# A change to a kernel

A Trainium2 kernel in Tile for eight cores. Each change is traced through the code before it is run; then its result is given, and at the end why.

## The inputs

From the reference program:

~~~python
kernel_name = 'mk_adaln_d1_jaxref_r2_c5599c'
~~~

The reference program's inputs, by name, type and shape, before any split over the cores:

~~~text
L0_attn_u: bfloat16 [4, 2048, 512]
L0_attn_W_omega: bfloat16 [64, 512]
L0_attn_b_omega: bfloat16 [64]
L0_attn_W_zeta: bfloat16 [64, 512]
L0_attn_b_zeta: bfloat16 [64]
L0_attn_W_B: bfloat16 [128, 512]
L0_attn_b_B: bfloat16 [128]
L0_attn_C: bfloat16 [512, 128]
L0_attn_D_mat: bfloat16 [512, 512]
L0_ffn_W_r: bfloat16 [512, 512]
L0_ffn_W_k: bfloat16 [512, 512]
L0_ffn_W_v: bfloat16 [512, 512]
L0_ffn_mu_r: bfloat16 [512]
L0_ffn_mu_k: bfloat16 [512]
L0_c: bfloat16 [4, 512]
L0_wmod: bfloat16 [512, 3072]
~~~

## The kernel

This version passes the check below. Lines that stand in the diff are not repeated here, as marked.

~~~python
# ... lines 1 to 9 stand in the diff
AF = mybir.ActivationFunctionType
ALU = mybir.AluOpType
ET = mybir.EngineType
POS = [0, 4, 2, 6, 1, 5, 3, 7]
# ... lines 14 to 436 stand in the diff
~~~

## The check

Each version is built for the chip and then run in the instruction-level simulator with its race detector on. The run must end, and the outputs must be finite and agree with the reference within bounds. A version can fail by a data race, a semaphore race, a deadlock, NaN or inf, wrong values, a read of memory that it has not written, or a refusal by the build. The simulator fills memory that was never written with NaN and refuses most reads of bytes that still belong to an earlier tile. Tile gives a tile its slot at its first write; tiles of one tag take their slots in the order in which the code first writes them, while other ready work may be reordered; a deadlock over slots is found when the kernel is built.

## Change 1, to the kernel above

~~~diff
--- before.py
+++ after.py
@@ -1,9 +1,10 @@
+import contextlib
 import numpy as np
 import concourse.bass as bass
 import concourse.tile as tile
 from concourse import mybir
 from concourse.libnrt import PhysicalAddress
-from concourse.replica_groups import logical_to_physical_core_id, get_cc_xor_peer_info
+from concourse.replica_groups import logical_to_physical_core_id
 from concourse.kernels.custom_comms.operand import get_peer_info
 BF = mybir.dt.bfloat16
 F32 = mybir.dt.float32
@@ -14,423 +15,438 @@
 INV = [POS.index(j) for j in range(8)]
 GROUP = [list(range(8))]
 def input_shard_spec():
-    return {"L0_c": (("core_a", "core_b"), None)}
-def peer(arm, rank):
+    return {
+        "L0_c": (("core_a", "core_b"), None),
+        "L0_attn_u": (("core_a", "core_b"), "hbm", None),
+    }
+def physical(arm, rank):
     base = arm.logical - arm.logical % 8
-    phys = logical_to_physical_core_id(base + rank, arm.node_id_4)
-    return get_peer_info(arm.pa, PhysicalAddress.from_phys(phys, node_id=arm.node_id_4))
+    return PhysicalAddress.from_phys(logical_to_physical_core_id(base + rank, arm.node_id_4), node_id=arm.node_id_4)
+def bc(ap, axis, n):
+    sh = list(ap.shape)
+    sh.insert(axis, n)
+    return ap.unsqueeze(axis).to_broadcast(sh)
 def kernel(tc, ins, outs):
     nc = tc.nc
-    pid = nc.partition_id()
-    u = ins["L0_attn_u"][:].rearrange("b t d -> (b t) d")
+    V, A, G, T_ = nc.vector, nc.scalar, nc.gpsimd, nc.tensor
     out = outs[0][:].rearrange("b t d -> (b t) d")
-    ident_np = np.eye(128, dtype=np.float32)
-    tab = np.zeros((8, 128, 16), np.float32)
-    for r in range(8):
-        tab[r, :, 0] = r % 2
-        if r % 2:
-            tab[r, :, 1 + r - 1] = 1.0
-    ident_d = nc.inline_tensor(ident_np, name="ident_tab")
-    tab_d = nc.inline_tensor(tab.reshape(8 * 128, 16), name="rank_tab")
-    import contextlib
+    usl = ins["L0_attn_u"][:].rearrange("b t d -> (b t) d").rearrange("(p j) d -> p j d", j=8)
+    tab = np.zeros((8, 128, 8), np.float32)
+    for r in range(1, 8, 2):
+        tab[r, :, r - 1] = 1.0
+    ident_d = nc.inline_tensor(np.eye(128, dtype=np.float32), name="ident_tab")
+    tab_d = nc.inline_tensor(tab.reshape(8 * 128, 8), name="rank_tab")
     es = contextlib.ExitStack()
     P = es.enter_context(tc.tile_pool(name="sb", bufs=1))
     W = es.enter_context(tc.tile_pool(name="work", bufs=3))
     PS = es.enter_context(tc.tile_pool(name="ps", bufs=1, space=bass.MemoryType.PSUM))
+    recvb = P.tile([128, 7, 8, 512], BF, name="recvb")
+    flat = recvb[:].rearrange("p r j d -> p (r j d)")
+    wmod = flat[:, 0:12288].rearrange("p (k n) -> p k n", k=4)
+    dnat = flat[:, 12288:14336].rearrange("p (k n) -> p k n", k=4)
+    wnat = {nm: flat[:, 14336 + 2048 * i : 16384 + 2048 * i].rearrange("p (k n) -> p k n", k=4) for i, nm in enumerate(("W_r", "W_k", "W_v"))}
+    cnat = flat[:, 20480:20992].rearrange("p (k c m) -> p k c m", k=4, c=2)
+    wp = flat[:, 20992:21504]
+    wb = flat[:, 21504:22016]
+    cdup = flat[:, 22016:23040].rearrange("p (k c a m) -> p k c a m", k=4, c=2, a=2)
     x = P.tile([128, 8, 512], BF, name="x")
-    usl = u[bass.ds(pid * 1024, 1024), :].rearrange("(p j) d -> p j d", j=8)
     identf = P.tile([128, 128], F32, name="identf")
-    rtab = P.tile([128, 16], F32, name="rtab")
-    nc.scalar.dma_start(out=identf[:], in_=ident_d[:, :])
-    for q in range(4):
-        nc.sync.dma_start(out=x[:, 2 * q : 2 * q + 2, :], in_=usl[:, 2 * q : 2 * q + 2, :])
     c4 = P.tile([4, 128], BF, name="c4")
-    nc.scalar.dma_start(out=c4[:], in_=ins["L0_c"][:, :].rearrange("a (k p) -> (a k) p", p=128))
-    wmodA = P.tile([128, 4, 1536], BF, name="wmodA", tag="wm")
+    brow = P.tile([12, 128], BF, name="brow")
+    rtab = P.tile([128, 8], F32, name="rtab")
     wm = ins["L0_wmod"][:, :].rearrange("(k p) n -> p k n", p=128)
-    nc.sync.dma_start(out=wmodA[:, :, 0:1024], in_=wm[:, :, 0:1024])
-    wp = P.tile([128, 512], BF, name="wp")
-    nc.scalar.dma_start(out=wp[0:64, :], in_=ins["L0_attn_W_omega"][:, :])
-    nc.scalar.dma_start(out=wp[64:128, :], in_=ins["L0_attn_W_zeta"][:, :])
-    wb = P.tile([128, 512], BF, name="wb")
-    nc.scalar.dma_start(out=wb[:], in_=ins["L0_attn_W_B"][:, :])
-    xp = P.tile([1, 512], BF, name="xp")
-    nc.scalar.dma_start(out=xp[:], in_=u[bass.ds(pid // 2 * 2048 + pid % 2 * 1023, 1), :])
-    nc.scalar.dma_start(out=rtab[:], in_=tab_d[bass.ds(pid * 128, 128), :])
-    bcol_b = P.tile([128, 4], BF, name="bcol_b")
-    for h in range(2):
-        sl = slice(h * 64, h * 64 + 64)
-        nc.gpsimd.dma_start(out=bcol_b[sl, 0:1], in_=ins["L0_attn_b_omega"][:].unsqueeze(1))
-        nc.gpsimd.dma_start(out=bcol_b[sl, 1:2], in_=ins["L0_attn_b_zeta"][:].unsqueeze(1))
-        nc.gpsimd.dma_start(out=bcol_b[sl, 2:3], in_=ins["L0_attn_b_B"][0:64].unsqueeze(1))
-        nc.gpsimd.dma_start(out=bcol_b[sl, 3:4], in_=ins["L0_attn_b_B"][64:128].unsqueeze(1))
-    mu_b = P.tile([128, 2, 4], BF, name="mu_b")
-    nc.gpsimd.dma_start(out=mu_b[:, 0, :], in_=ins["L0_ffn_mu_r"][:].rearrange("(k p) -> p k", p=128))
-    nc.gpsimd.dma_start(out=mu_b[:, 1, :], in_=ins["L0_ffn_mu_k"][:].rearrange("(k p) -> p k", p=128))
-    nc.sync.dma_start(out=wmodA[:, :, 1024:1536], in_=wm[:, :, 1024:1536])
-    dnat = P.tile([128, 4, 512], BF, name="dnat")
-    nc.sync.dma_start(out=dnat[:], in_=ins["L0_attn_D_mat"][:, :].rearrange("(k p) e -> p k e", p=128))
-    cnat = P.tile([128, 4, 2, 2, 64], BF, name="cnat")
-    cv = ins["L0_attn_C"][:, :].rearrange("(k p) (c m) -> p k c m", p=128, c=2)
-    for dup in range(2):
-        for k in range(4):
-            nc.sync.dma_start(out=cnat[:, k, :, dup, :], in_=cv[:, k])
-    wnat = {}
-    for nm in ("W_r", "W_k", "W_v"):
-        wnat[nm] = P.tile([128, 4, 512], BF, name="nat" + nm)
-        nc.sync.dma_start(out=wnat[nm][:], in_=ins["L0_ffn_" + nm][:, :].rearrange("(k p) e -> p k e", p=128))
+    def nat(nm):
+        return ins[nm][:, :].rearrange("(k p) e -> p k e", p=128)
+    nc.sync.dma_start(out=x[:, 0::4, :], in_=usl[:, 0::4, :])
+    A.dma_start(out=c4[:], in_=ins["L0_c"][:, :].rearrange("a (k p) -> (a k) p", p=128))
+    A.dma_start(out=x[:, 2::4, :], in_=usl[:, 2::4, :])
+    nc.sync.dma_start(out=x[:, 1::4, :], in_=usl[:, 1::4, :])
+    A.dma_start(out=identf[:], in_=ident_d[:, :])
+    nc.sync.dma_start(out=x[:, 3::4, :], in_=usl[:, 3::4, :])
+    nc.sync.dma_start(out=wmod[:, :, 0:1024], in_=wm[:, :, 0:1024])
+    nc.sync.dma_start(out=wp[0:64, :], in_=ins["L0_attn_W_omega"][:, :])
+    nc.sync.dma_start(out=wp[64:128, :], in_=ins["L0_attn_W_zeta"][:, :])
+    nc.sync.dma_start(out=wb[:], in_=ins["L0_attn_W_B"][:, :])
+    nc.sync.dma_start(out=wmod[:, :, 1024:1536], in_=wm[:, :, 1024:1536])
+    nc.sync.dma_start(out=dnat[:], in_=nat("L0_attn_D_mat"))
+    nc.sync.dma_start(out=cnat[:], in_=ins["L0_attn_C"][:, :].rearrange("(k p) (c m) -> p k c m", p=128, c=2))
+    nc.sync.dma_start(out=wnat["W_k"][:], in_=nat("L0_ffn_W_k"))
+    nc.sync.dma_start(out=wnat["W_r"][:], in_=nat("L0_ffn_W_r"))
+    nc.sync.dma_start(out=wmod[:, :, 1536:3072], in_=wm[:, :, 1536:3072])
+    nc.sync.dma_start(out=wnat["W_v"][:], in_=nat("L0_ffn_W_v"))
+    for a in range(2):
+        sl = slice(a * 64, a * 64 + 64)
+        G.dma_start(out=brow[0:1, sl], in_=ins["L0_attn_b_omega"][:].unsqueeze(0))
+        G.dma_start(out=brow[1:2, sl], in_=ins["L0_attn_b_zeta"][:].unsqueeze(0))
+        G.dma_start(out=brow[2:4, sl], in_=ins["L0_attn_b_B"][:].rearrange("(a m) -> a m", a=2))
+    G.dma_start(out=brow[4:8, :], in_=ins["L0_ffn_mu_r"][:].rearrange("(k p) -> k p", p=128))
+    G.dma_start(out=brow[8:12, :], in_=ins["L0_ffn_mu_k"][:].rearrange("(k p) -> k p", p=128))
+    sg = P.tile([4, 128], F32, name="sg")
+    sc = P.tile([4, 128], BF, name="sc")
+    A.activation(sg[:], c4[:], AF.Sigmoid)
+    V.tensor_mul(sc[:], sg[:], c4[:])
     ident = P.tile([128, 128], BF, name="ident")
-    nc.vector.tensor_copy(ident[:], identf[:])
-    bcol = P.tile([128, 4], F32, name="bcol")
-    nc.vector.tensor_copy(bcol[:], bcol_b[:])
-    nc.vector.tensor_scalar(bcol[:, 3:4], bcol[:, 3:4], 100.0, None, ALU.mult)
-    mu = P.tile([128, 2, 4], F32, name="mu")
-    nc.vector.tensor_copy(mu[:], mu_b[:])
-    epst = P.tile([128, 1], F32, name="epst")
-    nc.vector.memset(epst[:], 1e-5)
-    def ln_scale(mv, n, np_, tag):
-        rs = W.tile([np_, n], F32, name="rs" + tag, bufs=4)
-        nm = W.tile([np_, n], F32, name="nm" + tag, bufs=4)
-        nc.scalar.activation(rs[:], mv[:, :, 1], AF.Ln, bias=epst[0:np_])
-        nc.scalar.activation(rs[:], rs[:], AF.Exp, scale=-0.5)
-        nc.vector.scalar_tensor_tensor(nm[:], mv[:, :, 0], -1.0, rs[:], ALU.mult, ALU.mult)
-        return rs, nm
+    V.tensor_copy(ident[:], identf[:])
+    ka = P.tile([128, 3, 2, 64], BF, name="ka")
+    kb = P.tile([128, 3, 2, 64], BF, name="kb")
+    shl = P.tile([64, 192], F32, name="shl")
+    TT_ = P.tile([128, 3, 2, 2, 65], BF, name="TT")
+    for t in (ka, kb):
+        G.memset(t[:, :, :, 0:32], 0.0)
+        G.memset(t[:, 0, 0, 0:32], 1.0)
+        G.memset(t[:, 1, 1, 0:32], 1.0)
+    G.memset(shl[:], 0.0)
+    G.memset(TT_[:, :, :, 1, 64:65], 0.0)
+    ptc = PS.tile([128, 4], BF, name="ptc", tag="small", bufs=1)
+    T_.transpose(ptc[:], sc[:], ident[0:4, 0:4])
+    scT = P.tile([128, 4], BF, name="scT")
+    V.tensor_copy(scT[:], ptc[:])
+    mhalf = P.tile([128, 2], F32, name="mhalf")
+    G.memset(mhalf[:], -0.5)
+    def rstd(dst, var):
+        G.tensor_scalar(dst, var, 1e-5, None, ALU.add)
+        G.tensor_tensor(dst, dst, mhalf[:, 0 : dst.shape[1]], ALU.pow)
     xn = P.tile([128, 8, 512], BF, name="xn", tag="xn")
     mv1 = P.tile([128, 8, 2], F32, name="mv1")
-    for q in range(4):
-        for j in (2 * q, 2 * q + 1):
+    rs1 = P.tile([128, 8], F32, name="rs1")
+    for q in (0, 2, 1, 3):
+        for j in (q, q + 4):
             st = W.tile([128, 6], F32, name="st")
-            nc.vector.bn_stats(st[:], x[:, j, :])
-            nc.vector.bn_aggr(mv1[:, j, :], st[:])
-        rs, nm = ln_scale(mv1[:, 2 * q : 2 * q + 2, :], 2, 128, "a")
-        for i in range(2):
-            nc.vector.tensor_scalar(xn[:, 2 * q + i, :], x[:, 2 * q + i, :], rs[:, i : i + 1], nm[:, i : i + 1], ALU.mult, ALU.add)
-    stp = P.tile([1, 6], F32, name="stp")
-    mvp = P.tile([1, 1, 2], F32, name="mvp")
-    xnp = P.tile([1, 512], BF, name="xnp")
-    nc.vector.bn_stats(stp[:], xp[:])
-    nc.vector.bn_aggr(mvp[:, 0, :], stp[:])
-    rs, nm = ln_scale(mvp[:], 1, 1, "p")
-    nc.vector.tensor_scalar(xnp[:], xp[:], rs[:, 0:1], nm[:, 0:1], ALU.mult, ALU.add)
-    sc = P.tile([4, 128], BF, name="sc")
-    e4 = P.tile([4, 128], F32, name="e4")
-    nc.scalar.activation(e4[:], c4[:], AF.Exp, scale=-1.0)
-    nc.vector.tensor_scalar(e4[:], e4[:], 1.0, None, ALU.add)
-    nc.vector.reciprocal(e4[:], e4[:])
-    nc.vector.tensor_mul(sc[:], e4[:], c4[:])
-    ptc = PS.tile([128, 4], BF, name="ptc", tag="small", bufs=1)
-    nc.tensor.transpose(ptc[:], sc[:], ident[0:4, 0:4])
-    scT = P.tile([128, 4], BF, name="scT")
-    nc.vector.tensor_copy(scT[:], ptc[:])
+            V.bn_stats(st[:], x[:, j, :])
+            V.bn_aggr(mv1[:, j, :], st[:])
+        rstd(rs1[:, q::4], mv1[:, q::4, 1])
+        for j, eng in ((q, V), (q + 4, G)):
+            eng.tensor_scalar(xn[:, j, :], x[:, j, :], mv1[:, j, 0:1], rs1[:, j : j + 1], ALU.subtract, ALU.mult)
     modc = P.tile([128, 6, 4], F32, name="modc")
-    def mod_cols(wt, vs):
+    def mod_cols(vs, eng):
         pm = PS.tile([128, 24], F32, name="pm", tag="small", bufs=1)
         for v in vs:
             for b in range(4):
-                col = v * 4 + b
                 for k in range(4):
-                    nc.tensor.matmul(pm[:, col : col + 1], wt[:, k, (v % 3) * 512 + b * 128 : (v % 3) * 512 + (b + 1) * 128], scT[:, k : k + 1], start=(k == 0), stop=(k == 3))
-        v0, v1 = vs[0], vs[-1] + 1
-        nc.vector.tensor_copy(modc[:, v0:v1, :], pm[:, v0 * 4 : v1 * 4].rearrange("p (a b) -> p a b", b=4))
+                    T_.matmul(pm[:, v * 4 + b : v * 4 + b + 1], wmod[:, k, v * 512 + b * 128 : v * 512 + (b + 1) * 128], scT[:, k : k + 1], start=(k == 0), stop=(k == 3))
+        lo, hi = vs[0], vs[-1] + 1
+        src = pm[:, lo * 4 : hi * 4].rearrange("p (a b) -> p a b", b=4)
+        if eng is A:
+            A.copy(modc[:, lo:hi, :], src)
+        else:
+            eng.tensor_copy(modc[:, lo:hi, :], src)
     def gate(v):
         t = W.tile([128, 4], F32, name="gt")
         m = W.tile([128, 4], F32, name="gm_")
-        nc.vector.tensor_scalar(t[:], modc[:, v, :], 0.0, 2.0, ALU.is_ge, ALU.mult)
-        nc.vector.tensor_scalar(t[:], t[:], -1.0, None, ALU.add)
-        nc.vector.tensor_mul(m[:], modc[:, v, :], t[:])
-        nc.vector.scalar_tensor_tensor(modc[:, v, :], m[:], 0.25, t[:], ALU.max, ALU.mult)
-    mod_cols(wmodA, [0, 1])
-    nc.vector.tensor_scalar(modc[:, 1, :], modc[:, 1, :], 1.0, None, ALU.add)
-    def transpose4(dst, src, parts=128):
+        G.tensor_scalar(t[:], modc[:, v, :], 0.0, 2.0, ALU.is_ge, ALU.mult)
+        G.tensor_scalar(t[:], t[:], -1.0, None, ALU.add)
+        G.tensor_mul(m[:], modc[:, v, :], t[:])
+        G.tensor_scalar(m[:], m[:], 0.25, None, ALU.max)
+        G.tensor_mul(modc[:, v, :], m[:], t[:])
+    mod_cols([0, 1], V)
+    V.tensor_scalar(modc[:, 1, :], modc[:, 1, :], 1.0, None, ALU.add)
+    def transpose4(src):
         pt = PS.tile([128, 512], BF, name="pt", tag="pt", bufs=2)
         for i, s in enumerate(src):
-            nc.tensor.transpose(pt[:, i * 128 : (i + 1) * 128], s, ident[:])
+            T_.transpose(pt[:, i * 128 : (i + 1) * 128], s, ident[:])
         return pt
     wpT = P.tile([128, 4, 128], BF, name="wpT")
     wbT = P.tile([128, 4, 128], BF, name="wbT")
-    pt = transpose4(None, [wp[:, k * 128 : (k + 1) * 128] for k in range(4)])
-    nc.scalar.copy(wpT[:], pt[:].rearrange("p (k d) -> p k d", k=4))
-    pt = transpose4(None, [wb[:, k * 128 : (k + 1) * 128] for k in range(4)])
-    nc.scalar.copy(wbT[:], pt[:].rearrange("p (k d) -> p k d", k=4))
-    hT = P.tile([128, 4, 8, 128], BF, name="hT", tag="hT")
-    hpT = P.tile([128, 4], BF, name="hpT")
+    for src, dst in ((wp, wpT), (wb, wbT)):
+        pt = transpose4([src[:, k * 128 : (k + 1) * 128] for k in range(4)])
+        A.copy(dst[:], pt[:].rearrange("p (k d) -> p k d", k=4))
+    cols = P.tile([128, 12], F32, name="cols")
+    pb = PS.tile([128, 12], BF, name="pb", tag="small", bufs=1)
+    T_.transpose(pb[:], brow[:], ident[0:12, 0:12])
+    V.tensor_copy(cols[:], pb[:])
+    V.tensor_scalar(cols[:, 1:2], cols[:, 1:2], -1.0, None, ALU.mult)
+    V.tensor_scalar(cols[:, 3:4], cols[:, 3:4], 100.0, None, ALU.mult)
+    hT = P.tile([128, 4, 8, 128], BF, name="hT")
+    pj = {}
+    for nm in ("ze", "om", "fz", "fy"):
+        pj[nm] = PS.tile([128, 512], F32, name="p_" + nm, tag="mm", bufs=5)
     for g in range(2):
         for k in range(4):
-            pt = transpose4(None, [xn[:, POS[g * 4 + i], k * 128 : (k + 1) * 128] for i in range(4)])
+            pt = transpose4([xn[:, POS[g * 4 + i], k * 128 : (k + 1) * 128] for i in range(4)])
             dst = hT[:, k, g * 4 : g * 4 + 4, :]
             src = pt[:].rearrange("p (j t) -> p j t", j=4)
-            nc.scalar.activation(dst, src, AF.Identity, bias=modc[:, 0, k : k + 1], scale=modc[:, 1, k : k + 1])
-    pp = PS.tile([128, 8], BF, name="pp", tag="small", bufs=1)
-    for k in range(4):
-        nc.tensor.transpose(pp[:, 2 * k : 2 * k + 1], xnp[:, k * 128 : (k + 1) * 128], ident[0:1, 0:1])
-    hpf = P.tile([128, 4], F32, name="hpf")
-    nc.vector.tensor_mul(hpf[:], pp[:].rearrange("p (k t) -> p k t", t=2)[:, :, 0], modc[:, 1, :])
-    nc.vector.tensor_add(hpT[:], hpf[:], modc[:, 0, :])
-    def proj(wT, lo):
-        ps = PS.tile([128, 512], F32, name="proj", tag="mm", bufs=5)
-        for h in range(2):
+            if k % 2 == 0:
+                A.activation(dst, src, AF.Identity, bias=modc[:, 0, k : k + 1], scale=modc[:, 1, k : k + 1])
+            else:
+                V.tensor_scalar(dst, src, modc[:, 1, k : k + 1], modc[:, 0, k : k + 1], ALU.mult, ALU.add)
+        for nm, wT, lo in (("ze", wpT, 64), ("om", wpT, 0), ("fz", wbT, 0), ("fy", wbT, 64)):
             for k in range(4):
-                nc.tensor.matmul(ps[h * 64 : h * 64 + 64, :], wT[:, k, lo : lo + 64], hT[:, k, :, h * 64 : h * 64 + 64], start=(k == 0), stop=(k == 3))
-        return ps
-    p_om = proj(wpT, 0)
-    p_ze = proj(wpT, 64)
-    p_fz = proj(wbT, 0)
-    p_fy = proj(wbT, 64)
+                for h in range(2):
+                    T_.matmul(pj[nm][h * 64 : h * 64 + 64, g * 256 : g * 256 + 256], wT[:, k, lo : lo + 64], hT[:, k, g * 4 : g * 4 + 4, h * 64 : h * 64 + 64], start=(k == 0), stop=(k == 3), skip_group_check=True)
+    d = P.tile([128, 512], F32, name="d")
     om = P.tile([128, 512], F32, name="om")
-    sv = P.tile([128, 512], F32, name="sv")
-    nc.scalar.activation(om[:], p_om[:], AF.Softplus, bias=bcol[:, 0:1])
-    nc.scalar.activation(sv[:], p_ze[:], AF.Softplus, bias=bcol[:, 1:2])
-    nc.vector.tensor_scalar(om[:], om[:], 1e-4, 100.0, ALU.max, ALU.min)
-    g = P.tile([128, 512], BF, name="g")
+    g = P.tile([128, 512], F32, name="g")
+    s = P.tile([128, 512], F32, name="s")
+    gb = P.tile([128, 512], BF, name="gb")
     gm = P.tile([128, 512], BF, name="gm")
-    lg = P.tile([128, 512], F32, name="lg")
     a = P.tile([128, 512], BF, name="a")
-    nc.scalar.activation(om[:], om[:], AF.Square, scale=0.01)
-    nc.scalar.activation(lg[:], om[:], AF.Ln, bias=1.0)
-    nc.vector.tensor_copy(g[:], om[:])
-    nc.vector.tensor_scalar(gm[:], om[:], -1.0, 1.0, ALU.mult, ALU.add)
-    nc.vector.tensor_add(lg[:], lg[:], sv[:])
-    nc.scalar.activation(a[:], lg[:], AF.Exp, scale=-1.0)
     F = P.tile([128, 2, 512], BF, name="F")
-    nc.vector.tensor_scalar(F[:, 0, :], p_fz[:], bcol[:, 2:3], None, ALU.add)
-    nc.vector.tensor_scalar(F[:, 1, :], p_fy[:], 100.0, bcol[:, 3:4], ALU.mult, ALU.add)
-    mod_cols(wmodA, [2])
-    wmodB = P.tile([128, 4, 1536], BF, name="wmodB", tag="wm")
-    nc.sync.dma_start(out=wmodB[:], in_=wm[:, :, 1536:3072])
+    dum = P.tile([128, 1], F32, name="dum")
+    A.activation(d[:], pj["ze"][:], AF.Sigmoid, bias=cols[:, 1:2], scale=-1.0)
+    A.activation(om[:], pj["om"][:], AF.Softplus, bias=cols[:, 0:1])
+    A.activation(dum[:], om[:, 0:1], AF.Abs_reciprocal_sqrt)
+    V.tensor_scalar(om[:], om[:], 1e-4, 100.0, ALU.max, ALU.min)
+    V.scalar_tensor_tensor(g[:], om[:], 1e-4, om[:], ALU.mult, ALU.mult)
+    A.activation(s[:], g[:], AF.Abs_reciprocal_sqrt, bias=1.0)
+    A.activation(s[:], s[:], AF.Square)
+    G.tensor_copy(gb[:], g[:])
+    G.tensor_scalar(gm[:], g[:], -1.0, 1.0, ALU.mult, ALU.add)
+    V.tensor_scalar(F[:, 0, :], pj["fz"][:], cols[:, 2:3], None, ALU.add)
+    V.tensor_scalar(F[:, 1, :], pj["fy"][:], 100.0, cols[:, 3:4], ALU.mult, ALU.add)
+    V.tensor_mul(a[:], d[:], s[:])
+    def combine(dst, x1, x2, n):
+        pd = P.tile([128, 2, 3, 2, n], BF, name="pd", tag="pd")
+        for k in range(2):
+            V.tensor_mul(pd[:, k], bc(x2[:, k], 1, 3), bc(x1[:, :, k], 2, 2))
+        V.tensor_add(dst, pd[:, 0], pd[:, 1])
+        V.tensor_add(dst[:, 2], dst[:, 2], x2[:, 2])
+    X1 = P.tile([128, 3, 2, 256], BF, name="X1")
+    pr = P.tile([128, 256], BF, name="pr")
+    ta = P.tile([128, 256], BF, name="ta")
+    tb = P.tile([128, 2, 256], BF, name="tb")
+    tg = P.tile([128, 256], BF, name="tg")
+    e, l = slice(0, 256), slice(256, 512)
+    V.tensor_mul(ta[:], gb[:, l], F[:, 1, e])
+    V.tensor_sub(tb[:, 0, :], F[:, 0, e], ta[:])
+    V.tensor_add(tb[:, 1, :], F[:, 0, e], F[:, 1, e])
+    V.scalar_tensor_tensor(tg[:], gb[:, e], -1.0, gb[:, l], ALU.mult, ALU.subtract)
+    V.tensor_mul(pr[:], a[:, e], a[:, l])
+    A.mul(X1[:, 0, 1, :], pr[:], 2.0)
+    V.tensor_mul(tb[:], tb[:], bc(a[:, l], 1, 2))
+    V.tensor_add(X1[:, 2], tb[:], F[:, :, l])
+    V.tensor_mul(X1[:, 0, 0, :], pr[:], gm[:, l])
+    V.tensor_mul(X1[:, 1, 1, :], pr[:], gm[:, e])
+    V.tensor_mul(X1[:, 1, 0, :], tg[:], pr[:])
+    X2 = P.tile([128, 3, 2, 128], BF, name="X2")
+    X3 = P.tile([128, 3, 2, 64], BF, name="X3")
+    combine(X2[:], X1[:, :, :, 0:128], X1[:, :, :, 128:256], 128)
+    combine(X3[:], X2[:, :, :, 0:64], X2[:, :, :, 64:128], 64)
+    combine(ka[:, :, :, 32:64], X3[:, :, :, 0:64:2], X3[:, :, :, 1:64:2], 32)
+    fin, nxt = ka, kb
+    for sh in (1, 2, 4, 8, 16):
+        combine(nxt[:, :, :, 32:64], fin[:, :, :, 32 - sh : 64 - sh], fin[:, :, :, 32:64], 32)
+        fin, nxt = nxt, fin
+    topf = P.tile([128, 6], F32, name="topf")
+    V.tensor_copy(topf[:], fin[:, :, :, 63].rearrange("p c r -> p (c r)"))
+    ph = PS.tile([64, 6], F32, name="ph", tag="small", bufs=1)
+    T_.matmul(ph[:], identf[:, 64:128], topf[:], start=True, stop=True)
+    hi = P.tile([64, 6], F32, name="hi")
+    V.tensor_copy(hi[:], ph[:])
+    def affine(dst, m, st_, nm):
+        t1 = P.tile([64, 2], F32, name="af" + nm)
+        V.scalar_tensor_tensor(t1[:], m[:, 0:2], st_[:, 0:1], m[:, 4:6], ALU.mult, ALU.add)
+        V.scalar_tensor_tensor(dst, m[:, 2:4], st_[:, 1:2], t1[:], ALU.mult, ALU.add)
+    lo_ = topf[0:64, :]
+    tot = P.tile([64, 2], F32, name="tot")
+    affine(tot[:], hi[:], lo_[:, 4:6], "t")
+    every = P.tile([64, 8, 2], F32, name="every")
+    with tc.collective(replica_groups=GROUP, shared_outs=[every[:]], sems=1) as cc:
+        (recv,) = cc.sems
+        inc = cc.remote_dma_broadcast_einops(every[:], tot[:], remote_sem=recv, repeat="R p f -> S p R f")
+        V.tensor_copy(TT_[:, :, :, 0, 0:65:2], fin[:, :, :, 31:64])
+        combine(TT_[:, :, :, 0, 1:64:2], fin[:, :, :, 31:63], X3[:, :, :, 0:64:2], 32)
+        combine(TT_[:, :, :, 1, 0:64], TT_[:, :, :, 0, 0:64], X2[:, :, :, 0:64], 64)
+        last = V.tensor_copy(shl[:, 64:128], identf[0:64, 0:64])
+        cc.wait_inc(recv, inc, acquire=[every[:]])
+    nc.sync.dma_start(out=rtab[:], in_=tab_d[bass.ds(nc.sync.partition_id() * 128, 128), :])
+    cin = P.tile([64, 2], F32, name="cin")
+    ev = P.tile([64, 2, 8], F32, name="ev")
+    with tc.issue_after(last.ins):
+        V.tensor_mul(ev[:], every[:].rearrange("p r f -> p f r"), bc(rtab[0:64, :], 1, 2))
+    V.tensor_reduce(cin[:], ev[:], axis=mybir.AxisListType.X, op=ALU.add)
+    ini1 = P.tile([64, 2], F32, name="ini1")
+    affine(ini1[:], lo_, cin[:], "i")
+    pini = PS.tile([128, 2], F32, name="pini", tag="small", bufs=1)
+    T_.matmul(pini[:], shl[:, 64:192], cin[:], start=True, stop=False)
+    T_.matmul(pini[:], shl[:, 0:128], ini1[:], start=False, stop=True)
+    ini = P.tile([128, 2], F32, name="ini")
+    V.tensor_copy(ini[:], pini[:])
+    S = P.tile([128, 2, 8, 64], BF, name="S")
+    X7 = P.tile([128, 2, 64], BF, name="X7")
+    t2 = P.tile([128, 2, 2, 64], F32, name="t2")
+    t3 = P.tile([128, 2, 64], F32, name="t3")
+    V.scalar_tensor_tensor(t2[:], TT_[:, 0, :, :, 0:64], ini[:, 0:1], TT_[:, 2, :, :, 0:64], ALU.mult, ALU.add)
+    V.scalar_tensor_tensor(S[:, :, 0:2, :], TT_[:, 1, :, :, 0:64], ini[:, 1:2], t2[:], ALU.mult, ALU.add)
+    V.scalar_tensor_tensor(t3[:], TT_[:, 0, :, 0, 1:65], ini[:, 0:1], TT_[:, 2, :, 0, 1:65], ALU.mult, ALU.add)
+    V.scalar_tensor_tensor(X7[:], TT_[:, 1, :, 0, 1:65], ini[:, 1:2], t3[:], ALU.mult, ALU.add)
+    dn = P.tile([128, 2, 2, 128], BF, name="dn")
+    V.tensor_mul(dn[:], X1[:, 0:2, :, 0:128], bc(S[:, :, 0:2, :].rearrange("p r a c -> p r (a c)"), 2, 2))
+    V.tensor_add(dn[:, 0], dn[:, 0], dn[:, 1])
+    V.tensor_add(S[:, :, 2:4, :].rearrange("p r a c -> p r (a c)"), dn[:, 0], X1[:, 2, :, 0:128])
+    sf = S[:].rearrange("p r a c -> p r (a c)")
+    tl = P.tile([128, 256], BF, name="tl")
+    ul = P.tile([128, 2, 256], BF, name="ul")
+    V.tensor_mul(tl[:], gb[:, 0:256], sf[:, 1, 0:256])
+    V.tensor_sub(ul[:, 0, :], sf[:, 0, 0:256], tl[:])
+    V.tensor_add(ul[:, 1, :], sf[:, 0, 0:256], sf[:, 1, 0:256])
+    V.tensor_mul(ul[:], ul[:], bc(a[:, 0:256], 1, 2))
+    V.tensor_add(sf[:, :, 256:512], ul[:], F[:, :, 0:256])
+    mod_cols([2], A)
     gate(2)
     DT = P.tile([128, 4, 512], BF, name="DT")
     CT = P.tile([128, 2, 512], BF, name="CT")
     for b in range(4):
-        nc.vector.tensor_scalar(dnat[:, b, :], dnat[:, b, :], modc[:, 2, b : b + 1], None, ALU.mult)
-        nc.vector.tensor_scalar(cnat[:, b], cnat[:, b], modc[:, 2, b : b + 1], None, ALU.mult)
+        G.tensor_scalar(dnat[:, b, :], dnat[:, b, :], modc[:, 2, b : b + 1], None, ALU.mult)
+    for b in range(4):
+        G.tensor_scalar(cdup[:, b], bc(cnat[:, b], 2, 2), modc[:, 2, b : b + 1], None, ALU.mult)
     for k in range(4):
-        pt = transpose4(None, [dnat[:, b, k * 128 : (k + 1) * 128] for b in range(4)])
-        nc.scalar.copy(DT[:, k, :], pt[:])
+        pt = transpose4([dnat[:, b, k * 128 : (k + 1) * 128] for b in range(4)])
+        A.copy(DT[:, k, :], pt[:])
     for cpt in range(2):
-        pt = transpose4(None, [cnat[:, b, cpt].rearrange("p a m -> p (a m)") for b in range(4)])
-        nc.scalar.mul(CT[:, cpt, :], pt[:], 1.0 if cpt == 0 else 0.01)
-    V = nc.vector
-    def bc(ap, axis, n):
-        sh = list(ap.shape)
-        v = ap.unsqueeze(axis)
-        sh.insert(axis, n)
-        return v.to_broadcast(sh) if hasattr(v, "to_broadcast") else v.broadcast(axis, n)
-    X = []
-    X1 = P.tile([128, 3, 2, 256], BF, name="X1")
-    pr = P.tile([128, 256], BF, name="pr")
-    ta = P.tile([128, 256], BF, name="ta", tag="ta")
-    tb = P.tile([128, 2, 256], BF, name="tb", tag="tb")
-    e, l = slice(0, 256), slice(256, 512)
-    V.tensor_mul(ta[:], g[:, l], F[:, 1, e])
-    V.tensor_sub(tb[:, 0, :], F[:, 0, e], ta[:])
-    V.tensor_add(tb[:, 1, :], F[:, 0, e], F[:, 1, e])
-    V.tensor_mul(tb[:], tb[:], bc(a[:, l], 1, 2))
-    V.tensor_add(X1[:, 2], tb[:], F[:, :, l])
-    tg = P.tile([128, 256], BF, name="tg")
-    V.tensor_mul(pr[:], a[:, e], a[:, l])
-    V.tensor_mul(X1[:, 0, 0, :], pr[:], gm[:, l])
-    V.tensor_mul(X1[:, 1, 1, :], pr[:], gm[:, e])
-    V.tensor_scalar(X1[:, 0, 1, :], pr[:], 2.0, None, ALU.mult)
-    V.tensor_add(tg[:], g[:, e], g[:, l])
-    V.tensor_scalar(tg[:], tg[:], -1.0, None, ALU.mult)
-    V.tensor_mul(X1[:, 1, 0, :], tg[:], pr[:])
-    X.append(X1)
-    def combine(dst, x1, x2, n, nm):
-        pd = P.tile([128, 3, 2, 2, n], BF, name="pd" + nm, tag="pd")
-        for cc in range(3):
-            V.tensor_mul(pd[:, cc], x2[:, 0:2], bc(x1[:, cc], 2, 2))
-        V.tensor_add(dst, pd[:, :, 0], pd[:, :, 1])
-        V.tensor_add(dst[:, 2], dst[:, 2], x2[:, 2])
-    n = 256
-    cur = X1
-    lvl = 1
-    while n > 1:
-        n //= 2
-        nxt = P.tile([128, 3, 2, n], BF, name=f"X{lvl + 1}")
-        if n >= 64:
-            x1, x2 = cur[:, :, :, 0:n], cur[:, :, :, n : 2 * n]
-        else:
-            v = cur[:].rearrange("p c r (n t) -> p c r n t", t=2)
-            x1, x2 = v[:, :, :, :, 0], v[:, :, :, :, 1]
-        combine(nxt[:], x1, x2, n, str(lvl))
-        X.append(nxt)
-        cur = nxt
-        lvl += 1
-    top = X[8]
-    selt = identf
-    topf = P.tile([128, 6], F32, name="topf")
-    V.tensor_copy(topf[:], top[:].rearrange("p c r n -> p (c r n)"))
-    ph = PS.tile([64, 6], F32, name="ph", tag="small", bufs=1)
-    nc.tensor.matmul(ph[:], identf[:, 64:128], topf[:], start=True, stop=True)
-    hi = P.tile([64, 6], F32, name="hi")
-    V.tensor_copy(hi[:], ph[:])
-    def affine(dst, m, s, nm):
-        t1 = P.tile([64, 2], F32, name="af" + nm)
-        V.scalar_tensor_tensor(t1[:], m[:, 0:2], s[:, 0:1], m[:, 4:6], ALU.mult, ALU.add)
-        V.scalar_tensor_tensor(dst, m[:, 2:4], s[:, 1:2], t1[:], ALU.mult, ALU.add)
-    lo = topf[0:64, :]
-    tot = P.tile([64, 2], F32, name="tot")
-    affine(tot[:], hi[:], lo[:, 4:6], "t")
-    every = P.tile([64, 8, 2], F32, name="every")
-    with tc.collective(replica_groups=GROUP, shared_outs=[every[:]], sems=1) as cc:
-        (recv,) = cc.sems
-        inc = cc.remote_dma_broadcast_einops(every[:], tot[:], remote_sem=recv, repeat="R p f -> S p R f")
-        cc.wait_inc(recv, inc, acquire=[every[:]])
-    cin = P.tile([64, 2], F32, name="cin")
-    ev = P.tile([64, 2, 8], F32, name="ev")
-    V.tensor_mul(ev[:], every[:].rearrange("p r f -> p f r"), bc(rtab[0:64, 1:9], 1, 2))
-    V.tensor_reduce(cin[:], ev[:], axis=mybir.AxisListType.X, op=ALU.add)
-    ini1 = P.tile([64, 2], F32, name="ini1")
-    affine(ini1[:], lo, cin[:], "i")
-    pini = PS.tile([128, 2], F32, name="pini", tag="small", bufs=1)
-    shl = P.tile([64, 192], F32, name="shl")
-    V.memset(shl[:], 0.0)
-    V.tensor_copy(shl[:, 64:128], identf[0:64, 0:64])
-    nc.tensor.matmul(pini[:], shl[:, 64:192], cin[:], start=True, stop=False)
-    nc.tensor.matmul(pini[:], shl[:, 0:128], ini1[:], start=False, stop=True)
-    S = P.tile([128, 2, 8, 64], BF, name="S")
-    X7 = P.tile([128, 2, 64], BF, name="X7")
-    V.tensor_copy(S[:, :, 0, 0], pini[:])
-    def down(dst, M, s, sh, nm):
-        pd = P.tile([128, 2, 2] + sh, BF, name="dn" + nm)
-        for k in range(2):
-            V.tensor_mul(pd[:, k], M[:, k], bc(s[:, k], 1, 2))
-        V.tensor_add(pd[:, 0], pd[:, 0], pd[:, 1])
-        V.tensor_add(dst, pd[:, 0], M[:, 2])
-    down(X7[:, :, 63:64], top[:], S[:, :, 0, 0:1], [1], "e")
-    for lv in range(7, 1, -1):
-        m = X[lv]
-        N = 2 ** (8 - lv)
-        mv = m[:].rearrange("p c r (n t) -> p c r n t", t=2)[:, :, :, :, 0]
-        step = 64 // N
-        sv_ = S[:, :, 0, :].rearrange("p r (n t) -> p r n t", t=2 * step)
-        down(sv_[:, :, :, step], mv, sv_[:, :, :, 0], [N // 2], str(lv))
-    V.tensor_copy(X7[:, :, 0:63], S[:, :, 0, 1:64])
-    down(S[:, :, 1, :], X[1][:, :, :, 0:64], S[:, :, 0, :], [64], "j3")
-    down(S[:, :, 2:4, :].rearrange("p r a c -> p r (a c)"), X[0][:, :, :, 0:128], S[:, :, 0:2, :].rearrange("p r a c -> p r (a c)"), [128], "j2")
-    sf = S[:].rearrange("p r a c -> p r (a c)")
-    tl = P.tile([128, 256], BF, name="tl", tag="ta")
-    ul = P.tile([128, 2, 256], BF, name="ul", tag="tb")
-    V.tensor_mul(tl[:], g[:, 0:256], sf[:, 1, 0:256])
-    V.tensor_sub(ul[:, 0, :], sf[:, 0, 0:256], tl[:])
-    V.tensor_add(ul[:, 1, :], sf[:, 0, 0:256], sf[:, 1, 0:256])
-    V.tensor_mul(ul[:], ul[:], bc(a[:, 0:256], 1, 2))
-    V.tensor_add(sf[:, :, 256:512], ul[:], F[:, :, 0:256])
-    mod_cols(wmodB, [3, 4, 5])
-    gate(5)
-    V.tensor_scalar(modc[:, 4, :], modc[:, 4, :], 1.0, None, ALU.add)
-    for b in range(4):
-        V.tensor_scalar(wnat["W_v"][:, b, :], wnat["W_v"][:, b, :], modc[:, 5, b : b + 1], None, ALU.mult)
+        pt = transpose4([cdup[:, b, cpt].rearrange("p a m -> p (a m)") for b in range(4)])
+        A.mul(CT[:, cpt, :], pt[:], 1.0 if cpt == 0 else 0.01)
     WT = {}
-    for nm in ("W_r", "W_k", "W_v"):
+    def weight(nm):
         WT[nm] = P.tile([128, 4, 512], BF, name="T" + nm)
         for k in range(4):
-            pt = transpose4(None, [wnat[nm][:, b, k * 128 : (k + 1) * 128] for b in range(4)])
-            nc.scalar.copy(WT[nm][:, k, :], pt[:])
+            pt = transpose4([wnat[nm][:, b, k * 128 : (k + 1) * 128] for b in range(4)])
+            A.copy(WT[nm][:, k, :], pt[:])
+    weight("W_k")
+    weight("W_r")
+    mod_cols([3, 4, 5], A)
+    G.tensor_scalar(modc[:, 4, :], modc[:, 4, :], 1.0, None, ALU.add)
+    gate(5)
+    for b in range(4):
+        G.tensor_scalar(wnat["W_v"][:, b, :], wnat["W_v"][:, b, :], modc[:, 5, b : b + 1], None, ALU.mult)
+    weight("W_v")
     x1 = P.tile([128, 8, 512], BF, name="x1")
     n2 = P.tile([128, 8, 512], BF, name="n2", tag="xn")
     h2 = P.tile([128, 4, 9, 128], BF, name="h2")
+    yps = {}
+    def attn_pre(j):
+        ps = yps[j] = PS.tile([128, 512], F32, name="y", tag="mm", bufs=5)
+        for k in range(4):
+            T_.matmul(ps[:], hT[:, k, INV[j], :], DT[:, k, :], start=(k == 0), stop=False, skip_group_check=True)
+        T_.matmul(ps[:], ident[:], x[:, j, :], start=False, stop=False, skip_group_check=True)
     def attn_tile(j):
-        ps = PS.tile([128, 512], F32, name="y", tag="mm", bufs=5)
-        for k in range(4):
-            nc.tensor.matmul(ps[:], hT[:, k, INV[j], :], DT[:, k, :], start=(k == 0), stop=False, skip_group_check=True)
-        nc.tensor.matmul(ps[:], ident[:], x[:, j, :], start=False, stop=False, skip_group_check=True)
+        if j not in yps:
+            attn_pre(j)
+        ps = yps[j]
         for cpt in range(2):
             for h in range(2):
                 sl = slice(h * 64, h * 64 + 64)
                 lh = X7[sl, cpt, :] if j == 7 else S[sl, cpt, INV[j + 1], :]
-                nc.tensor.matmul(ps[sl, :], lh, CT[sl, cpt, :], start=False, stop=(cpt == 1), skip_group_check=True)
+                T_.matmul(ps[sl, :], lh, CT[sl, cpt, :], start=False, stop=(cpt == 1), skip_group_check=True)
         st = W.tile([128, 6], F32, name="st2")
-        mv = W.tile([128, 1, 2], F32, name="mv2")
+        mv = W.tile([128, 2], F32, name="mv2")
+        rs = W.tile([128, 1], F32, name="rs2")
+        A.copy(x1[:, j, :], ps[:])
         V.bn_stats(st[:], ps[:])
-        V.bn_aggr(mv[:, 0, :], st[:])
-        rs, nm = ln_scale(mv[:], 1, 128, "b")
-        nc.scalar.activation(n2[:, j, :], ps[:], AF.Identity, bias=nm[:, 0:1], scale=rs[:, 0:1])
-        V.tensor_copy(x1[:, j, :], ps[:])
-    cinb = P.tile([64, 2], BF, name="cinb")
-    V.tensor_copy(cinb[:], cin[:])
-    pp1 = PS.tile([1, 512], F32, name="pp1", tag="mm", bufs=5)
-    for k in range(4):
-        nc.tensor.matmul(pp1[:], hpT[:, k : k + 1], DT[:, k, :], start=(k == 0), stop=False)
-    nc.tensor.matmul(pp1[:], ident[0:1, 0:1], xp[:], start=False, stop=False)
-    for cpt in range(2):
-        nc.tensor.matmul(pp1[:], cinb[:, cpt : cpt + 1], CT[0:64, cpt, :], start=False, stop=(cpt == 1))
-    st = P.tile([1, 6], F32, name="stq")
-    mvq = P.tile([1, 1, 2], F32, name="mvq")
-    n2p = P.tile([1, 512], BF, name="n2p")
-    V.bn_stats(st[:], pp1[:])
-    V.bn_aggr(mvq[:, 0, :], st[:])
-    rs, nm = ln_scale(mvq[:], 1, 1, "q")
-    nc.scalar.activation(n2p[:], pp1[:], AF.Identity, bias=nm[:, 0:1], scale=rs[:, 0:1])
-    pp2 = PS.tile([128, 8], BF, name="pp2", tag="small", bufs=1)
-    for k in range(4):
-        nc.tensor.transpose(pp2[:, 2 * k : 2 * k + 1], n2p[:, k * 128 : (k + 1) * 128], ident[0:1, 0:1])
-    hq = P.tile([128, 4], F32, name="hq")
-    V.tensor_mul(hq[:], pp2[:].rearrange("p (k t) -> p k t", t=2)[:, :, 0], modc[:, 4, :])
-    V.tensor_add(hq[:], hq[:], modc[:, 3, :])
-    V.tensor_scalar(h2[:, :, 0, 0], hq[:], rtab[:, 0:1], None, ALU.mult)
-    for grp in ([4, 5, 6, 7], [0, 1, 2, 3]):
-        for j in grp:
-            attn_tile(j)
-        for k in range(4):
-            pt = transpose4(None, [n2[:, j, k * 128 : (k + 1) * 128] for j in grp])
-            nc.scalar.activation(h2[:, k, grp[0] + 1 : grp[3] + 2, :], pt[:].rearrange("p (j t) -> p j t", j=4), AF.Identity, bias=modc[:, 3, k : k + 1], scale=modc[:, 4, k : k + 1])
-        if grp[0] == 4:
-            nc.gpsimd.tensor_copy(h2[:, :, 0, 1:128], h2[:, :, 8, 0:127])
-    o = P.tile([128, 8, 512], BF, name="o", tag="hT")
-    recvb = P.tile([128, 7, 8, 512], BF, name="recvb")
-    for g0 in (0, 4):
-        xr = P.tile([128, 4, 512], BF, name=f"xr{g0}", tag="xr")
-        xk = P.tile([128, 4, 512], BF, name=f"xk{g0}", tag="xk")
-        kT = P.tile([128, 4, 512], BF, name=f"kT{g0}", tag="kT")
-        for k in range(4):
-            cu = h2[:, k, g0 + 1 : g0 + 5, :].rearrange("p a c -> p (a c)")
-            pv = h2[:, k, g0 : g0 + 4, :].rearrange("p a c -> p (a c)")
-            df = W.tile([128, 512], BF, name="df")
-            V.tensor_sub(df[:], cu, pv)
-            for i, t in ((1, xk), (0, xr)):
-                V.tensor_scalar(t[:, k, :], df[:], mu[:, i, k : k + 1], None, ALU.mult)
-                V.tensor_add(t[:, k, :], t[:, k, :], pv)
-        for d in range(4):
-            ps = PS.tile([128, 512], F32, name="pk", tag="mm", bufs=5)
+        V.bn_aggr(mv[:], st[:])
+        rstd(rs[:], mv[:, 1:2])
+        V.tensor_scalar(n2[:, j, :], x1[:, j, :], mv[:, 0:1], rs[:], ALU.subtract, ALU.mult)
+    def to_h2(js):
+        n = len(js)
+        for k0 in range(0, 4, 4 // n):
+            ks = range(k0, k0 + 4 // n)
+            pt = transpose4([n2[:, j, k * 128 : (k + 1) * 128] for k in ks for j in js])
+            for i, k in enumerate(ks):
+                A.activation(h2[:, k, js[0] + 1 : js[0] + 1 + n, :], pt[:, i * n * 128 : (i + 1) * n * 128].rearrange("p (j t) -> p j t", j=n), AF.Identity, bias=modc[:, 3, k : k + 1], scale=modc[:, 4, k : k + 1])
+    xm = {}
+    def mix(j0):
+        cu = h2[:, :, j0 + 1 : j0 + 3, :].rearrange("p k a c -> p k (a c)")
+        pv = h2[:, :, j0 : j0 + 2, :].rearrange("p k a c -> p k (a c)")
+        df = W.tile([128, 4, 256], BF, name="df", bufs=2)
+        V.tensor_sub(df[:], cu, pv)
+        for i in (1, 0):
+            t = xm[j0, i] = W.tile([128, 4, 256], BF, name=f"xm{i}", bufs=2)
             for k in range(4):
-                nc.tensor.matmul(ps[:], WT["W_k"][:, k, d * 128 : (d + 1) * 128], xk[:, k, :], start=(k == 0), stop=(k == 3))
-            kr = W.tile([128, 512], BF, name="kr")
-            nc.scalar.activation(kr[:], ps[:], AF.Relu)
-            V.tensor_mul(kT[:, d, :], kr[:], kr[:])
-        for i in range(4):
-            j = g0 + i
+                m = cols[:, 4 + 4 * i + k : 5 + 4 * i + k]
+                if i == 1:
+                    G.tensor_scalar(t[:, k, :], df[:, k, :], m, None, ALU.mult)
+                else:
+                    A.mul(t[:, k, :], df[:, k, :], m)
+            V.tensor_add(t[:], t[:], pv)
+    o = P.tile([128, 8, 512], BF, name="o")
+    def ffn(j0):
+        xk, xr = xm[j0, 1], xm[j0, 0]
+        kT = W.tile([128, 4, 256], BF, name="kT", bufs=2)
+        for d2 in range(2):
+            ps = PS.tile([128, 2, 256], F32, name="pk", tag="mm", bufs=5)
+            for di in range(2):
+                for k in range(4):
+                    dd = 2 * d2 + di
+                    T_.matmul(ps[:, di, :], WT["W_k"][:, k, dd * 128 : (dd + 1) * 128], xk[:, k, :], start=(k == 0), stop=(k == 3), skip_group_check=True)
+            kr = W.tile([128, 2, 256], BF, name="kr")
+            A.activation(kr[:], ps[:], AF.Relu)
+            V.tensor_mul(kT[:, 2 * d2 : 2 * d2 + 2, :], kr[:], kr[:])
+        for i in range(2):
+            j = j0 + i
             sl = slice(i * 128, (i + 1) * 128)
             pr_ = PS.tile([128, 512], F32, name="pr_", tag="mm", bufs=5)
             for k in range(4):
-                nc.tensor.matmul(pr_[:], xr[:, k, sl], WT["W_r"][:, k, :], start=(k == 0), stop=(k == 3))
+                T_.matmul(pr_[:], xr[:, k, sl], WT["W_r"][:, k, :], start=(k == 0), stop=(k == 3))
             r = W.tile([128, 512], BF, name="r")
-            nc.scalar.activation(r[:], pr_[:], AF.Sigmoid)
+            A.activation(r[:], pr_[:], AF.Sigmoid)
             pv_ = PS.tile([128, 512], F32, name="pv_", tag="mm", bufs=5)
             for k in range(4):
-                nc.tensor.matmul(pv_[:], kT[:, k, sl], WT["W_v"][:, k, :], start=(k == 0), stop=(k == 3))
+                T_.matmul(pv_[:], kT[:, k, sl], WT["W_v"][:, k, :], start=(k == 0), stop=(k == 3))
             rv = W.tile([128, 512], BF, name="rv")
             V.tensor_mul(rv[:], r[:], pv_[:])
-            nc.gpsimd.tensor_add(o[:, j, :], rv[:], x1[:, j, :])
-    npc = 4
-    with tc.collective(replica_groups=GROUP, shared_outs=[recvb[:]], sems=npc) as cc:
-        for arm in tc.SwitchCoreId([ET.Pool, ET.SP], n=256):
-            rank = arm.logical % 8
-            if rank == 0:
-                cc.wait_entry_barrier(synchronizes=[recvb[:]])
-            for q in range(npc):
-                js = slice(2 * q, 2 * q + 2)
+            V.tensor_add(o[:, j, :], rv[:], x1[:, j, :])
+    for j in (7, 3, 5, 1, 6):
+        attn_pre(j)
+    for j in (7, 5, 6):
+        attn_tile(j)
+    to_h2([5])
+    to_h2([6, 7])
+    hl = P.tile([128, 4], BF, name="hl")
+    ev2 = P.tile([128, 8, 4], BF, name="ev2")
+    G.tensor_copy(hl[:], h2[:, :, 8, 127])
+    with tc.collective(replica_groups=GROUP, shared_outs=[ev2[:]], sems=1) as cc:
+        (recv,) = cc.sems
+        inc = cc.remote_dma_broadcast_einops(ev2[:], hl[:], remote_sem=recv, repeat="R p f -> S p R f")
+        mix(6)
+        for j in (3, 4):
+            attn_tile(j)
+        to_h2([3, 4])
+        mix(4)
+        G.tensor_copy(h2[:, :, 0, 1:128], h2[:, :, 8, 0:127])
+        ffn(6)
+        cc.wait_inc(recv, inc, acquire=[ev2[:]])
+    sel = P.tile([128, 4, 8], F32, name="sel")
+    V.tensor_mul(sel[:], ev2[:].rearrange("p r f -> p f r"), bc(rtab[:], 1, 4))
+    selr = P.tile([128, 4], F32, name="selr")
+    V.tensor_reduce(selr[:], sel[:], axis=mybir.AxisListType.X, op=ALU.add)
+    V.tensor_copy(h2[:, :, 0, 0], selr[:])
+    pairs = [6, 4, 2, 0]
+    def rows(lo, n, j0, w):
+        return out[lo * 1024 : (lo + n) * 1024, :].rearrange("(r p j) d -> p r j d", r=n, j=8)[:, :, j0 : j0 + w, :]
+    with tc.collective(replica_groups=GROUP, shared_outs=[recvb[:]], sems=4) as cc:
+        def gather(arm, q):
+            inc = 0
+            for s in range(1, 8):
+                inc += bin(get_peer_info(physical(arm, s), arm.pa).peer_dma_mask).count("1")
+            j0 = pairs[q]
+            cc.wait_inc(cc.sems[q], inc, acquire=[recvb[:, :, j0 : j0 + 2, :]])
+            nc.sync.dma_start(out=rows(1, 7, j0, 2).rearrange("p r j d -> p r (j d)"), in_=recvb[:, :, j0 : j0 + 2, :].rearrange("p r j d -> p r (j d)"))
+        def ship(q):
+            j0 = pairs[q]
+            for arm in tc.SwitchCoreId([ET.Pool, ET.SP], n=256):
+                rank = arm.logical % 8
                 if rank:
-                    pi = peer(arm, 0)
-                    cc.remote_dma(recvb[:, rank - 1, js, :], o[:, js, :], remote_sem=cc.sems[q], pid=pi.peer_pid, routing_id=pi.peer_routing_id, dma_engine_mask=pi.peer_dma_mask)
+                    pi = get_peer_info(arm.pa, physical(arm, 0))
+                    cc.remote_dma(recvb[:, rank - 1, j0 : j0 + 2, :], o[:, j0 : j0 + 2, :], remote_sem=cc.sems[q], pid=pi.peer_pid, routing_id=pi.peer_routing_id, dma_engine_mask=pi.peer_dma_mask)
                 else:
-                    nc.sync.dma_start(out=out[0:1024, :].rearrange("(p j) d -> p j d", j=8)[:, js, :], in_=o[:, js, :])
-                    tot_inc = 0
-                    base = arm.logical - arm.logical % 8
-                    for s in range(1, 8):
-                        sp = PhysicalAddress.from_phys(logical_to_physical_core_id(base + s, arm.node_id_4), node_id=arm.node_id_4)
-                        tot_inc += bin(get_peer_info(sp, arm.pa).peer_dma_mask).count("1")
-                    cc.wait_inc(cc.sems[q], tot_inc, acquire=[recvb[:]])
-                    for s in range(1, 8):
-                        nc.sync.dma_start(out=out[s * 1024 : (s + 1) * 1024, :].rearrange("(p j) d -> p j d", j=8)[:, js, :], in_=recvb[:, s - 1, js, :])
+                    if q == 0:
+                        cc.wait_entry_barrier(synchronizes=[recvb[:]])
+                    nc.sync.dma_start(out=rows(0, 1, j0, 2)[:, 0], in_=o[:, j0 : j0 + 2, :])
+                    if q > 0:
+                        gather(arm, q - 1)
+                    if q == 3:
+                        gather(arm, q)
+        ship(0)
+        for j in (1, 2):
+            attn_tile(j)
+        to_h2([1, 2])
+        mix(2)
+        ffn(4)
+        ship(1)
+        attn_tile(0)
+        to_h2([0])
+        mix(0)
+        ffn(2)
+        ship(2)
+        ffn(0)
+        ship(3)
     es.close()
~~~

### Trace

1. Inventory of the hunks, in order.
   - Imports, `physical`, `bc`; `L0_attn_u` becomes sharded; `tab` shrinks to 8 columns.
   - `recvb` is declared first, and `wmod`, `dnat`, `wnat`, `cnat`, `wp`, `wb`, `cdup` become slices of it.
   - The loads are reordered; `brow` replaces the bias columns.
   - LN moves to `rstd` on GpSimd; `pj` fills per half; `a` comes from sigmoid and reciprocal square root.
   - The scan becomes `ka`/`kb` plus `TT_`.
   - A second collective carries `hl`; the attention and FFN loops go by pairs; `ship`/`gather` split the last collective.

2. Shard. `c4` takes `(a k)` into 4 rows with k=4, so one row of c per (core_a, core_b) pair, four groups. The removed slice was `pid * 1024` of the 2048-row sequences. With "hbm" halving time, each core holds 1024 rows, and `(p j)` with j=8 gives p=128. The shapes agree.

3. Overlay bounds in bf16 elements of `flat` (7·8·512 = 28672). `wmod` is 4·3072 = 12288; `dnat` ends at 14336; `wnat` starts at 14336, 16384 and 18432 and ends at 20480; `cnat` is 4·2·64 = 512, to 20992; `wp` and `wb` reach 22016; `cdup` is 4·2·2·64 = 1024, to 23040. Nothing overlaps, and every slice has a DMA or a GpSimd write before its reads.

4. Can a peer write `recvb` while rank 0 still reads weights there? The bytes are one tile, named in `shared_outs=[recvb[:]]` and in `wait_entry_barrier(synchronizes=[recvb[:]])`. The weight reads are traced earlier as accesses of that tile, the last being `weight("W_v")`, so the collective's entry depends on them. Rank 0 takes the barrier at q=0, before any `gather`. No schedule in the printed code lets a later weight read appear.

5. Bias columns. `brow` rows 0, 1, 2:4, 4:8 and 8:12 are written, both halves of rows 0 to 3 included. `pb` is [128,12] bf16 with an even count and unit step, so the Trainium skill's paired 2-byte transpose write lands each element at its own address. `cols[:, 4+4*i+k]` gives mu_r for i=0 and mu_k for i=1, matching `xm[j0, 0]` as xr and `xm[j0, 1]` as xk.

6. Decay. The old `a` was exp(-(ln(1+g)+softplus(z+b))). The new `d` is sigmoid(-z-b), since column 1 is negated, and that equals exp(-softplus). `s` is (1/sqrt(1+g))² = 1/(1+g), with `g` = 1e-4·om². The product is the same.

7. PSUM groups in `pj`: for k, h=0 covers quadrants 0 and 1, h=1 covers 2 and 3. Do their `start` flags clear each other? The Trainium skill's PSUM page limits the clear to the bank times the written quadrants, so no. The g=1 start clears bits over finished g=0 columns, whose data stay and receive no further matmul. In `ffn`, `pk` runs di outer and k inner, so the first group is complete before the second starts.

8. Scan by hand. The left pads 0:32 of `ka` and `kb` hold the identity. With sh=1, position 32 reads 31 (identity) and keeps its own map; position 63 joins 62 and 63. After sh=16 position 63 joins all 32 pairs. Five swaps end with `fin` = `kb`. `TT_[..., 0, 0:65:2]` takes 33 columns from 31:64, giving exclusive prefixes and the total at column 64. The odd columns (32) append the even `X3` block. `X7` reads 1:65, all written. Plane a=1 is read only at 0:64, written by `combine`. In `combine`, `pd[:, k]` is [128,3,2,n], and both broadcasts give that shape.

9. Rank selection. `tab[r,:,r-1]` is one for odd r. `hl` is index 8, column 127, so j=7, p=127: local token 1023. Even ranks get zero, as the removed `rtab[:, 0:1]` factor gave. `ev2` is [128,8,4], and `rtab[:]` broadcast is [128,4,8] against `p f r`.

10. Shifts in `h2`. `mix(6)` reads indices 6..8, from tiles 5, 6, 7: written by `to_h2([5])` and `to_h2([6, 7])`. `mix(4)` reads 4..6; `mix(2)` reads 2..4 after `to_h2([1, 2])`; `mix(0)` reads 0..2, where column 0 comes from `selr` and 1:128 from index 8. All are written before their reads.

11. Slots of PSUM. Tags take pt 2, mm 5, small 1: eight banks. `attn_pre` for 7, 3, 5, 1, 6 holds all five mm banks. Does the sixth tile, y of j=4, wait for ever? `attn_tile(7)`, (5), (6) need only `CT`, `S` and `X7`, and free three banks by their copy and bn_stats; (3) frees another. `ffn(6)` runs while only y1 stays held. Its completion needs no later mm tile, so the wait ends. The small tag is used one tile at a time, each read straight after its writes. `xm` at two buffers: `mix(2)` needs the pair of `mix(6)`, read by the already traced `ffn(6)`.

12. Cross-core waits. In the two broadcasts each core sends before `wait_inc`, so no cycle arises. In the last, ranks 1 to 7 send q without waiting for a gather. Rank 0 gathers q−1 at ship q, and both 2 and 3 at q=3: sems 0, 1, 2, 3 each once. Each `inc` sums the seven senders' mask bits, as the removed loop did. `pairs` covers all eight j.

13. Legality. No GpSimd operand is PSUM: `rstd` reads `mv`, a SBUF tile, and `cdup` reads `cnat`. `ALU.pow` with a tensor exponent on GpSimd, and `Abs_reciprocal_sqrt`, are new; the Trainium skill does not say either is refused or allowed. The base is variance + 1e-5, positive, so no NaN follows.

14. Space. `recvb` stays 56 KiB and absorbs the weights that stood beside it; growth elsewhere (`o` 8 KiB, f32 `g`, the two-buffer pairs) is smaller than about 40 KiB of removed tiles.

15. Forecast. No fault was found. The riskiest access is the peers' write into `recvb` over old weights, closed by `shared_outs=[recvb[:]]`. The remaining doubt is the builder's acceptance of the new operations and of the split switch blocks. A pass is expected.

Verdict before the run: it passes the check (chance of passing: 75 in 100).

### Result

The version passed the check.

## Why change 1 passed

A near version was refused by the build:

~~~text
AssertionError: tensor_scalar on nc.gpsimd: op0=add and op1=pow must each be one of bypass, add, subtract, mult, max, min, is_equal, is_gt, is_ge, is_le, is_lt, the Pool engine's TENSOR_SCALAR op set (neuron-cc: NCC_IXCG966 "Instruction engine check failed (Pool)"; a bit-vector op pair is a Vector-engine-only form there, NCC_IBIR766). not_equal and the bit-vector ops run on nc.vector.tensor_scalar; divide, pow, mod and abs_max on neither engine's tensor_scalar
~~~

From that version to this one:

~~~diff
--- before.py
+++ after.py
@@ -102,6 +102,9 @@
     scT = P.tile([128, 4], BF, name="scT")
     V.tensor_copy(scT[:], ptc[:])
+    mhalf = P.tile([128, 2], F32, name="mhalf")
+    G.memset(mhalf[:], -0.5)
     def rstd(dst, var):
-        G.tensor_scalar(dst, var, 1e-5, -0.5, ALU.add, ALU.pow)
+        G.tensor_scalar(dst, var, 1e-5, None, ALU.add)
+        G.tensor_tensor(dst, dst, mhalf[:, 0 : dst.shape[1]], ALU.pow)
     xn = P.tile([128, 8, 512], BF, name="xn", tag="xn")
     mv1 = P.tile([128, 8, 2], F32, name="mv1")
@@ -401,5 +404,4 @@
         G.tensor_copy(h2[:, :, 0, 1:128], h2[:, :, 8, 0:127])
         ffn(6)
-        last = V.nop() if False else None
         cc.wait_inc(recv, inc, acquire=[ev2[:]])
     sel = P.tile([128, 4, 8], F32, name="sel")
~~~

The place where the near version broke at build is the new normalisation on the Pool engine. The near version wrote `G.tensor_scalar(dst, var, 1e-5, -0.5, ALU.add, ALU.pow)`, and the build refused it: the message lists the ops that Pool's tensor_scalar may use, `pow` is not among them, and it says `pow` is on neither engine's tensor_scalar. The rule comes from the message.

This version keeps only `ALU.add` in `G.tensor_scalar(dst, var, 1e-5, None, ALU.add)` and moves the power into `G.tensor_tensor(dst, dst, mhalf[:, 0 : dst.shape[1]], ALU.pow)`, with the exponent held in the tile that `G.memset(mhalf[:], -0.5)` fills. The two calls of `rstd` pass two columns (`rs1[:, q::4]`) and one (`rs[:]`), so `[128, 2]` covers both. The other line removed, `last = V.nop() if False else None`, only binds `None` and issues nothing, so the repair rests on `rstd`. The build accepted that form and the values agreed; a chip was not run.

At run time the weight slices of `recvb` are the risk. They are one tile named in `shared_outs=[recvb[:]]`, and rank 0 takes `cc.wait_entry_barrier(synchronizes=[recvb[:]])` in its q=0 arm; no run without those lines is shown.

The trace in hindsight. The forecast was right. Step 13 met the deciding place, the `pow` operand, but left it open as a guess; the result settles that doubt, and the one over split switch blocks. Step 4 carries the run-time risk.

In step 8 the five swaps do end with `fin` = `kb`, and the total at column 64 belongs to plane 0, the plane that its sentence names. In step 11 `attn_tile(3)` and `attn_tile(4)` come before `ffn(6)`, so y1 is indeed the one bank still held.

To carry over. When normalisation moves to the Pool engine, check each op of every `tensor_scalar` against that instruction's allowed set: here `pow` was refused there but accepted as a `tensor_tensor` with a filled exponent tile.
